# Prefetching the residual tiles for the final combine during the expert loop: buffer layout, load schedule and combine waits

A Trainium2 kernel in raw Bass, reviewed for correctness before it was run.

## The reference

~~~python
import numpy as np
import jax
import jax.numpy as jnp
def _softmax(x, axis=-1):
    return jax.nn.softmax(x, axis=axis)
def _gelu(x):
    return jax.nn.gelu(x, approximate=True)
def _silu(x):
    return jax.nn.silu(x)
def _sigmoid(x):
    return jax.nn.sigmoid(x)
def _layernorm(x, axis=-1, eps=1e-05):
    m = jnp.mean(x, axis=axis, keepdims=True)
    v = jnp.var(x, axis=axis, keepdims=True)
    return (x - m) / jnp.sqrt(v + eps)
def _scatter_add(tgt, idx, src, axis=0):
    return tgt.at[idx].add(src)
def _segment_sum(src, seg, n):
    return jax.ops.segment_sum(src, seg, n)
kernel_name = 'mk_gnn_ffn_d1_gnn_r8_4796fd'
def setup_inputs(seed: int=0):
    np.random.seed(seed)
    _w = jnp.asarray
    def _rec_inputs():
        import jax
        import jax.numpy as jnp
        _gk = jax.random.key(seed)
        x = -8.776e-05 + 1 * jax.random.normal(jax.random.fold_in(_gk, 1), (6250, 512), jnp.float32)
        src = jax.random.randint(jax.random.fold_in(_gk, 2), (100000,), 0, 6250, jnp.int32)
        dst = jax.random.randint(jax.random.fold_in(_gk, 3), (100000,), 0, 6250, jnp.int32)
        _o = jnp.argsort(dst, stable=True)
        src = src[_o]
        dst = dst[_o]
        return (x, src, dst)
    x, src, dst = _rec_inputs()
    def _L0_gnn_setup():
        import jax, jax.numpy as jnp
        import numpy as np
        N, E, D = (1250, 20000, 512)
        def _sage_layer(h, src, dst, W_self, W_neigh, b, n_nodes):
            agg = jax.ops.segment_sum(h[src], dst, num_segments=n_nodes)
            deg = jax.ops.segment_sum(jnp.ones_like(dst, dtype=h.dtype), dst, num_segments=n_nodes)
            h_neigh = agg / jnp.maximum(deg, 1.0)[:, None]
            return jax.nn.relu(h @ W_self + h_neigh @ W_neigh + b)
        key = jax.random.key(seed)
        ks = jax.random.split(key, 8)
        scale = 1.0 / np.sqrt(D)
        return {'feats': jax.random.normal(ks[0], (N, D), dtype=jnp.float32), 'src': jax.random.randint(ks[1], (E,), 0, N, dtype=jnp.int32), 'dst': jax.random.randint(ks[2], (E,), 0, N, dtype=jnp.int32), 'W_self1': jax.random.normal(ks[3], (D, D), dtype=jnp.float32) * scale, 'W_neigh1': jax.random.normal(ks[4], (D, D), dtype=jnp.float32) * scale, 'b1': jnp.zeros((D,), dtype=jnp.float32), 'W_self2': jax.random.normal(ks[5], (D, D), dtype=jnp.float32) * scale, 'W_neigh2': jax.random.normal(ks[6], (D, D), dtype=jnp.float32) * scale, 'b2': jnp.zeros((D,), dtype=jnp.float32)}
    _L0_gnn_all = _L0_gnn_setup()
    _L0_gnn_in = {k: v for k, v in _L0_gnn_all.items() if k in ('W_self1', 'W_neigh1', 'b1', 'W_self2', 'W_neigh2', 'b2')}
    del _L0_gnn_all
    def _L0_ffn_setup():
        import jax, jax.numpy as jnp
        import numpy as np
        EPS = 1e-05
        TOP_K = 2
        def _moe_forward(x, Wg, W1, b1, W2, b2, gamma, beta):
            B, S, D = x.shape
            xf = x.reshape(-1, D)
            logits = xf @ Wg
            topv, topi = jax.lax.top_k(logits, TOP_K)
            gate_w = jax.nn.softmax(topv, axis=-1)
            h = jax.nn.relu(jnp.einsum('td,edh->teh', xf, W1) + b1[None])
            y = jnp.einsum('teh,ehd->ted', h, W2) + b2[None]
            mu = jnp.mean(y, axis=-1, keepdims=True)
            var = jnp.mean((y - mu) ** 2, axis=-1, keepdims=True)
            y = (y - mu) / jnp.sqrt(var + EPS) * gamma[None] + beta[None]
            y_sel = jnp.take_along_axis(y, topi[:, :, None], axis=1)
            out = jnp.sum(gate_w[:, :, None] * y_sel, axis=1)
            return out.reshape(B, S, D)
        key = jax.random.key(seed)
        ks = jax.random.split(key, 8)
        B, S, D, H, E = (4, 256, 512, 512, 8)
        sd = lambda fan_in: 1.0 / np.sqrt(fan_in)
        x = jax.random.normal(ks[0], (B, S, D), dtype=jnp.float32)
        Wg = jax.random.uniform(ks[1], (D, E), jnp.float32, -sd(D), sd(D))
        W1 = jax.random.uniform(ks[2], (E, D, H), jnp.float32, -sd(D), sd(D))
        b1 = jax.random.uniform(ks[3], (E, H), jnp.float32, -sd(D), sd(D))
        W2 = jax.random.uniform(ks[4], (E, H, D), jnp.float32, -sd(H), sd(H))
        b2 = jax.random.uniform(ks[5], (E, D), jnp.float32, -sd(H), sd(H))
        gamma = jnp.ones((E, D), jnp.float32)
        beta = jnp.zeros((E, D), jnp.float32)
        return {'x': x, 'Wg': Wg, 'W1': W1, 'b1': b1, 'W2': W2, 'b2': b2, 'gamma': gamma, 'beta': beta}
    _L0_ffn_all = _L0_ffn_setup()
    _L0_ffn_in = {k: v for k, v in _L0_ffn_all.items() if k in ('Wg', 'W1', 'b1', 'W2', 'b2', 'gamma', 'beta')}
    del _L0_ffn_all
    return {'x': x, 'src': src, 'dst': dst, 'L0_gnn_W_self1': _L0_gnn_in['W_self1'], 'L0_gnn_W_neigh1': _L0_gnn_in['W_neigh1'], 'L0_gnn_b1': _L0_gnn_in['b1'], 'L0_gnn_W_self2': _L0_gnn_in['W_self2'], 'L0_gnn_W_neigh2': _L0_gnn_in['W_neigh2'], 'L0_gnn_b2': _L0_gnn_in['b2'], 'L0_ffn_Wg': _L0_ffn_in['Wg'], 'L0_ffn_W1': _L0_ffn_in['W1'], 'L0_ffn_b1': _L0_ffn_in['b1'], 'L0_ffn_W2': _L0_ffn_in['W2'], 'L0_ffn_b2': _L0_ffn_in['b2'], 'L0_ffn_gamma': _L0_ffn_in['gamma'], 'L0_ffn_beta': _L0_ffn_in['beta']}
def reference(x, src, dst, L0_gnn_W_self1, L0_gnn_W_neigh1, L0_gnn_b1, L0_gnn_W_self2, L0_gnn_W_neigh2, L0_gnn_b2, L0_ffn_Wg, L0_ffn_W1, L0_ffn_b1, L0_ffn_W2, L0_ffn_b2, L0_ffn_gamma, L0_ffn_beta):
    import jax
    import jax.numpy as jnp
    def _L0_gnn_ref(feats, src, dst, W_self1, W_neigh1, b1, W_self2, W_neigh2, b2):
        import jax, jax.numpy as jnp
        import numpy as np
        N, E, D = (1250, 20000, 512)
        def _sage_layer(h, src, dst, W_self, W_neigh, b, n_nodes):
            agg = jax.ops.segment_sum(h[src], dst, num_segments=n_nodes)
            deg = jax.ops.segment_sum(jnp.ones_like(dst, dtype=h.dtype), dst, num_segments=n_nodes)
            h_neigh = agg / jnp.maximum(deg, 1.0)[:, None]
            return jax.nn.relu(h @ W_self + h_neigh @ W_neigh + b)
        n_nodes = feats.shape[0]
        h = _sage_layer(feats, src, dst, W_self1, W_neigh1, b1, n_nodes)
        h = _sage_layer(h, src, dst, W_self2, W_neigh2, b2, n_nodes)
        return h
    def _L0_ffn_ref(x, Wg, W1, b1, W2, b2, gamma, beta):
        import jax, jax.numpy as jnp
        import numpy as np
        EPS = 1e-05
        TOP_K = 2
        def _moe_forward(x, Wg, W1, b1, W2, b2, gamma, beta):
            B, S, D = x.shape
            xf = x.reshape(-1, D)
            logits = xf @ Wg
            topv, topi = jax.lax.top_k(logits, TOP_K)
            gate_w = jax.nn.softmax(topv, axis=-1)
            h = jax.nn.relu(jnp.einsum('td,edh->teh', xf, W1) + b1[None])
            y = jnp.einsum('teh,ehd->ted', h, W2) + b2[None]
            mu = jnp.mean(y, axis=-1, keepdims=True)
            var = jnp.mean((y - mu) ** 2, axis=-1, keepdims=True)
            y = (y - mu) / jnp.sqrt(var + EPS) * gamma[None] + beta[None]
            y_sel = jnp.take_along_axis(y, topi[:, :, None], axis=1)
            out = jnp.sum(gate_w[:, :, None] * y_sel, axis=1)
            return out.reshape(B, S, D)
        return _moe_forward(x, Wg, W1, b1, W2, b2, gamma, beta)
    x = x + _L0_gnn_ref(_layernorm(x, axis=-1), src, dst, L0_gnn_W_self1, L0_gnn_W_neigh1, L0_gnn_b1, L0_gnn_W_self2, L0_gnn_W_neigh2, L0_gnn_b2)
    x = x + _L0_ffn_ref(_layernorm(x, axis=-1)[None], L0_ffn_Wg, L0_ffn_W1, L0_ffn_b1, L0_ffn_W2, L0_ffn_b2, L0_ffn_gamma, L0_ffn_beta)[0]
    return x
_drawn_inputs = setup_inputs
def setup_inputs(seed=0):
    import zlib
    import numpy as np
    out = dict(_drawn_inputs(seed))
    spreads = {'L0_gnn_b1': (0.0, 0.1),
     'L0_gnn_b2': (0.0, 0.1),
     'L0_ffn_gamma': (1.0, 0.2),
     'L0_ffn_beta': (0.0, 0.1)}
    factors = {}
    for name, (base, spread) in spreads.items():
        noise = np.random.default_rng([zlib.crc32(name.encode()), seed]).standard_normal(out[name].shape)
        drawn = base * np.exp(spread * noise) if base else spread * noise
        out[name] = jnp.asarray(drawn.astype(out[name].dtype))
    for name, factor in factors.items():
        out[name] = (out[name] * factor).astype(out[name].dtype)
    return out
~~~

## The kernel before

This version passed the check below.

Parts that the change does not touch are left out, as marked.

~~~python
from contextlib import ExitStack
import numpy as np
import concourse.bass as bass
from concourse import mybir
F32 = mybir.dt.float32
F32R = mybir.dt.float32r
I32 = mybir.dt.int32
U32 = mybir.dt.uint32
ALU = mybir.AluOpType
ACT = mybir.ActivationFunctionType
AX = mybir.AxisListType
P = 128
N, D, E = 6250, 512, 100000
NE = 8
KC = D // P
NT = -(-N // P)
LAST = N - P
EPS = 1e-5
PACK = 1024
ST = 17
RING = 6
EB, EP = 7, 112
ET = EB * EP
ETP = ET + ST
FAR = 1.0e6
CHUNKS = {0: 6, 6: 6, 12: 5}
SELW = 3
LN_ROWS = 4
LN_CH = -(-N // (P * LN_ROWS))
LN_BUF = 4
LN_LEFT = N - (LN_CH - 1) * P * LN_ROWS
assert 0 < LN_LEFT <= P
WSPLIT_AT = 6
REGION = (NT + 1) * P
YT = 2 * NT + NE + 1
TQ = YT + 1
CB = 7
def start_of(g):
    return min(g * P, LAST)
def build(nc, x, src, dst, w_self1, w_neigh1, b1, w_self2, w_neigh2, b2, Wg, W1, eb1, W2, eb2, gamma, beta, out):
    xn_d = nc.dram_tensor("xn_scratch", (N, D), F32, kind="Internal").ap()
    h1_d = nc.dram_tensor("h1_scratch", (N, D), F32, kind="Internal").ap()
    x2_d = nc.dram_tensor("x2_scratch", (N, D), F32, kind="Internal").ap()
    disp_d = nc.dram_tensor("dispatch_scratch", (NE * REGION, D), F32, kind="Internal").ap()
    y_d = nc.dram_tensor("expert_out_scratch", (YT * P, D), F32, kind="Internal").ap()
    with ExitStack() as ctx:
        def sem(name):
            return ctx.enter_context(nc.semaphore(name))
        def sbc(c, name, shape, dt=F32):
            return c.enter_context(nc.sbuf_tensor(name, shape, dt))
        def sb(name, shape, dt=F32):
            return sbc(ctx, name, shape, dt)
        ident = sb("ident", [P, P])
        upper = sb("upper", [P, P])
        row0 = sb("row0", [P, P])
        onesq = sb("onesq", [P, P])
        iota = sb("iota", [P, P])
        srcT = sb("srcT", [P, ETP], I32)
        dstT = sb("dstT", [P, ETP])
        start_col = sb("start_col", [P, NT + 1])
        iota_g = sb("iota_g", [P, 2, P])
        rdeg = sb("rdeg", [P, NT])
        zero2 = sb("zero2", [2, P], F32R)
        zero_row = sb("zero_row", [2, D], F32R)
        one2 = sb("one2", [2, P], F32R)
        ones_col = sb("ones_col", [P, 2], F32R)
        eps_col = sb("eps_col", [P, 1])
        rsel = sb("rsel", [2, 2])
# ... lines 69 to 92 left out
        run = sb("run", [P, NE])
        with ExitStack() as c1:
            ln_in = [sbc(c1, f"ln_in{i}", [P, LN_ROWS, D]) for i in range(LN_BUF)]
            ln_out = [sbc(c1, f"ln_out{i}", [P, LN_ROWS, D]) for i in range(LN_BUF)]
# ... lines 97 to 121 left out
        with ExitStack() as c2:
# ... lines 123 to 155 left out
            pos_c = sbc(c2, "pos_c", [P, 2 * NT, NE - 1])
            pos_s = sbc(c2, "pos_s", [P, 2 * NT])
            tcum = sbc(c2, "tcum", [1, NE + 1])
            tq_i = sbc(c2, "tq_i", [1, TQ], I32)
            tq = sbc(c2, "tq", [1, TQ])
            ti_c = rows[:, 4, 0:NE * NT].rearrange("p (e t) -> p e t", e=NE)
            t_cmp, t_val = (rows[0:1, i:i + 2, :].rearrange("p a d -> p (a d)")[:, 0:TQ * NE]
                            .rearrange("p (q e) -> p q e", e=NE) for i in (0, 2))
            t_e = sbc(c2, "t_e", [1, TQ])
            t_row = sbc(c2, "t_row", [1, TQ])
            ebase_i = sbc(c2, "ebase_i", [P, NE], I32)
            ebase = sbc(c2, "ebase", [P, NE])
            zrow = r_hi[:, 0, :].bitcast(F32)
        with ExitStack() as c3:
            m_x = sbc(c3, "m_x", [P, D])
            m_xT = sbc(c3, "m_xT", [P, 2, KC, P], F32R)
            m_h = sbc(c3, "m_h", [P, D])
            m_hT = sbc(c3, "m_hT", [P, 2, KC, P], F32R)
            m_n = sbc(c3, "m_n", [P, D])
            m_ng = sbc(c3, "m_ng", [P, D])
            m_y = sbc(c3, "m_y", [P, D])
            m_bst = sbc(c3, "m_bst", [P, 6])
            m_mv = sbc(c3, "m_mv", [P, 2])
            m_std = sbc(c3, "m_std", [P, 1])
            m_r = sbc(c3, "m_r", [P, 1])
            m_b = sbc(c3, "m_b", [P, 1])
            gam = sbc(c3, "gam", [P, 2, D])
            bet = sbc(c3, "bet", [P, 2, D])
        with ExitStack() as c4:
            c_y = sbc(c4, "c_y", [P, CB, 2, D])
            c_x = sbc(c4, "c_x", [P, CB, D])
            c_t = sbc(c4, "c_t", [P, CB, D])
            c_idx = sbc(c4, "c_idx", [P, CB, 2], I32)
        ps = ctx.enter_context(nc.psum_tensor("ps", [P, 8, 512], F32))
        aT_p, sT_p, dense_p, xT_p = (ps[:, i, :] for i in range(2, 6))
        lg_p, pre_p = ps[:, 6, 0:NE], ps[:, 7, 0:2 * NE]
        def agg_of(g):
            return ps[:, g % 2, :] if isinstance(g, int) else \
                ps[:, bass.ds(g % 2, 1), :].rearrange("p a d -> p (a d)")
        def deg_of(g):
            return ps[:, 6 + g % 2, 0:2] if isinstance(g, int) else \
                ps[:, bass.ds(g % 2 + 6, 1), 0:2].rearrange("p a d -> p (a d)")
        mxT_p, mh_p, mhT_p, my_p = (ps[:, i, :] for i in range(4))
        s_const = sem("s_const")
        s_constv = sem("s_constv")
        s_ln_in = [sem(f"s_ln_in{i}") for i in range(LN_BUF)]
        s_ln_st = sem("s_ln_st")
        s_ln_mv = sem("s_ln_mv")
        s_ln_std = sem("s_ln_std")
        s_ln_r = sem("s_ln_r")
        s_ln_b = sem("s_ln_b")
        s_ln_out = sem("s_ln_out")
        s_xn = [sem(f"s_xn{i}") for i in range(LN_BUF)]
        s_pad = sem("s_pad")
        s_edges = sem("s_edges")
        s_tab = sem("s_tab")
        s_tabT = sem("s_tabT")
        s_raw = sem("s_raw")
        s_brow = sem("s_brow")
        s_raw_p = sem("s_raw_p")
        s_brow_p = sem("s_brow_p")
        s_split = sem("s_split")
        s_wset = sem("s_wset")
        s_wg = sem("s_wg")
        s_whi = sem("s_whi")
        s_wlo = sem("s_wlo")
        s_bstep = sem("s_bstep")
        s_bset = sem("s_bset")
        s_passed = sem("s_passed")
        s_const2 = sem("s_const2")
        s_cv2 = sem("s_cv2")
        s_gate = sem("s_gate")
        s_place = sem("s_place")
        s_yzero = sem("s_yzero")
        names = ("iota idx idxx hi lo seg hix lox segx node rdeg0 rdeg evac aggT aggHi aggLo self selfT selfHi "
                 "selfLo selfUsed dense res store xt bst mv std rstd nmr xn2 xns xT xTc logit lg mx ix e01 mask pref "
                 "run prod pos posi scat").split()
        L = [{n: sem(f"s{l + 1}_{n}") for n in names if (n[:4] != "rdeg" if l else n not in
              ("xt bst mv std rstd nmr xn2 xns xT xTc logit lg mx ix e01 mask pref run prod pos "
               "posi scat").split())} for l in range(2)]
        s_rows = [sem(f"s_rows{k}") for k in range(ST)]
        L_rows = [s_rows + [sem(f"s{l + 1}_rows_loop")] for l in range(2)]
        s_cnt = sem("s_cnt")
        s_gexp = sem("s_gexp")
        s_zero = sem("s_zero")
        M = {n: sem(f"m_{n}") for n in ("x xT xHi xLo h relu hT hHi hLo y bst mv std r b norm gam out "
                                        "store aff").split()}
        s_cidx = sem("s_cidx")
        s_cy, CY0 = s_rows[0:CB], 2 * NT * 16
        s_cx = sem("s_cx")
        s_ct = sem("s_ct")
        s_cacc = sem("s_cacc")
        s_out = sem("s_out")
        CONST, CONSTV = 18, 11
        TAB_DONE = 26
        CNT_DONE = 27
        block = ctx.enter_context(nc.Block())
        def value(eng, cell, top):
            return eng.value_load(cell, min_val=0, max_val=top)
        def all_tiles(eng):
            return eng.value_load(tab_tiles[0:1, NE:NE + 1], min_val=2 * NT, max_val=YT - 1)
        def last_but_one(eng):
            return eng.value_load(tab_end[0:1, 0:1], min_val=2 * NT - 2, max_val=YT - 3)
        def weights_hi(act, n, par):
            act.wait_ge(s_raw, n * 32 + 32)
            for m in range(2):
                act.activation(wts[par][:, m, 0], w_raw[:, m], ACT.Copy).then_inc(s_whi, 1)
        def weights_lo(dve, n, par):
            for m in range(2):
                dve.wait_ge(s_whi, n * 2 + m + 1)
                dve.tensor_tensor(wts[par][:, m, 1], w_raw[:, m], wts[par][:, m, 0].bitcast(F32),
                                  ALU.subtract).then_inc(s_wlo, 1)
        def ln_part(t, c):
            return t[:] if c < LN_CH - 1 else t[0:LN_LEFT, 0:1]
        def ln_rows(c):
            return range(LN_ROWS if c < LN_CH - 1 else 1)
        def all_xn(eng):
            for i in range(LN_BUF):
                eng.wait_ge(s_xn[i], 16 * len(range(i, LN_CH, LN_BUF)))
        def biases(dve, n, par):
            dve.wait_ge(s_brow, n * 32 + 32)
            for m in range(2):
# ... lines 278 to 280 left out
                dve.tensor_scalar(bias_t[:], bias[par][:, m, :].bitcast(F32), rsel[:, 1:2], None,
                                  ALU.mult).then_inc(s_bstep, 1)
                dve.tensor_scalar(bias_u[:], bias_raw[:, m, :], rsel[:, 0:1], None, ALU.mult).then_inc(s_bstep, 1)
                dve.wait_ge(s_bstep, at + 3)
                dve.tensor_tensor(bias[par][:, m, :], bias_t[:], bias_u[:], ALU.add).then_inc(s_bstep, 1)
            dve.wait_ge(s_bstep, (n + 1) * 8)
            dve.sem_inc(s_wset, 1)
# ... lines 288 to 290 left out
        def within(v, top):
            return v if isinstance(v, int) else v.with_bounds(min_val=0, max_val=top)
        def layer(eng, step, hooks, table, opening=None, tail=None, loop_end=None):
            back = max([d for fs in hooks.values() for _, d in fs] + [0])
            def tile(g):
                def cell(t, i):
                    return t[0:1, i:i + 1] if isinstance(g, int) else t[0:1, bass.ds(i, 1)]
                packed = value(eng, cell(table, g if table is tab_tile else g + 1), ET * PACK + ET)
                t0, n = within(packed // PACK, ET), within(packed % PACK, ET)
# ... lines 300 to 327 left out
        def free_at(g, k):
# ... lines 329 to 332 left out
            return g * ST + (RING + min(k - (ST % RING - 1), 0))
        def rows_at(t, n):
            return t[start_of(n):start_of(n) + P, :] if isinstance(n, int) else t[bass.ds(n * P, P), :]
        @block.sync
        def _(sp):
# ... lines 338 to 376 left out
            for l, own, res_d, res in ((0, xn_d, h1_d, h_t), (1, h1_d, x2_d, x2_t)):
                S = L[l]
# ... lines 379 to 383 left out
                def load_tile(n):
                    if not (isinstance(n, int) and n == 0):
                        alone(sp, S["selfT"], n)
                        sp.wait_ge(S["self"], n * 16)
                    elif l == 1:
                        sp.wait_ge(L[0]["selfT"], NT)
                    sp.dma_start(self_t[:], rows_at(own, n)).then_inc(S["self"], 16)
                    if l == 1:
                        if not (isinstance(n, int) and n == 0):
                            sp.wait_ge(S["res"], n)
                            sp.wait_ge(S["xt"], n * 16)
                        sp.dma_start(x_t[:], rows_at(x, n)).then_inc(S["xt"], 16)
                def store_tile(n):
                    sp.wait_ge(S["res"], n + 1)
                    if isinstance(n, int):
                        sp.wait_ge(S["store"], 16 * n)
                    sp.dma_start(rows_at(res_d, n), res[:]).then_inc(S["store"], 16)
                load_tile(0)
                with sp.Fori(0, NT - 2) as n:
                    load_tile(n + 1)
                    store_tile(n)
                if l == 1:
                    load_set(3, W1[1], W2[1], eb1[1:2], eb2[1:2])
                load_tile(NT - 1)
                sp.wait_ge(S["res"], NT - 1)
                sp.dma_start(res_d[(NT - 2) * P:(NT - 1) * P, :], res[:]).then_inc(S["store"], 16)
                store_tile(NT - 1)
            sp.wait_ge(L[1]["scat"], 32 * NT)
            sp.wait_ge(s_cnt, 2)
            for e in range(NE):
                r = value(sp, tab_rows[0:1, e:e + 1], (NE - 1) * REGION + NT * P)
                sp.dma_start(disp_d[bass.ds(r, P), :], zrow).then_inc(s_zero, 16)
            sp.wait_ge(s_zero, 16 * NE)
            sp.wait_ge(s_cnt, CNT_DONE)
            def load_x(q):
                row = value(sp, tab_row[0:1, q:q + 1] if isinstance(q, int) else tab_row[0:1, bass.ds(q, 1)],
                            NE * REGION - P)
                if not (isinstance(q, int) and q == 0):
                    sp.wait_ge(M["xT"], q)
                sp.dma_start(m_x[:], disp_d[bass.ds(row, P), :]).then_inc(M["x"], 16)
            def store_y(q):
                alone(sp, M["out"], q + 2)
                sp.dma_start(y_d[q * P:(q + 1) * P, :] if isinstance(q, int) else y_d[bass.ds(q * P, P), :],
                             m_y[:]).then_inc(M["store"], 16)
            qT = all_tiles(sp)
            load_x(0)
            load_x(1)
            load_x(2)
            with sp.Fori(2, qT) as q:
                load_x(q + 1)
                store_y(q - 2)
            qe = last_but_one(sp)
            store_y(qe)
            store_y(qe + 1)
            alone(sp, M["store"], qT * 16)
            alone(sp, M["xLo"], qT + 1)
            sp.wait_ge(s_wset, NE + 2)
            def combine_loads(a):
                for j in range(CB):
                    n = a * CB + j
                    if not (isinstance(a, int) and a == 0):
                        alone(sp, s_ct, n - CB + 1)
                    sp.dma_start(c_x[:, j, :], rows_at(x2_d, n)).then_inc(s_cx, 16)
            def combine_stores(a):
                for j in range(CB):
                    n = a * CB + j
                    sp.wait_ge(s_cacc, n + 1)
                    if isinstance(n, int) and n == NT - 1:
                        sp.wait_ge(s_out, 16 * n)
                    sp.dma_start(rows_at(out, n), c_t[:, j, :]).then_inc(s_out, 16)
            combine_loads(0)
            with sp.Fori(0, NT // CB - 2) as a:
                combine_stores(a)
                combine_loads(a + 1)
            combine_stores(NT // CB - 2)
            combine_loads(NT // CB - 1)
            combine_stores(NT // CB - 1)
            sp.wait_ge(s_out, 16 * NT)
        @block.gpsimd
        def _(pool):
            k = [0]
            def did(ins, wait=False):
                k[0] += 1
                ins.then_inc(s_const, 1)
                if wait:
                    pool.wait_ge(s_const, k[0])
            pool.memset(ed_i[:, 1, EB - 1, :], int(FAR)).then_inc(s_pad, 1)
            pool.memset(ed_i[:, 0, EB - 1, :], 0).then_inc(s_pad, 1)
            did(pool.iota(iota_i[:], pattern=[[1, P]], base=0, channel_multiplier=0))
            did(pool.iota(thr_i[:], pattern=[[P, NT]], base=0, channel_multiplier=0))
            did(pool.iota(tid_i[:], pattern=[[EP, EB]], base=0, channel_multiplier=1))
            did(pool.iota(rseli[:], pattern=[[1, 2]], base=0, channel_multiplier=1))
            did(pool.memset(eps_col[:], EPS))
            did(pool.memset(zero2[:].bitcast(F32), 0.0))
            did(pool.memset(one2[:].bitcast(F32), 1.0))
            did(pool.memset(ones_col[:].bitcast(F32), 1.0))
            did(pool.memset(onesq[:], 1.0))
            did(pool.memset(row0[:], 0.0), wait=True)
            did(pool.memset(row0[0:1, :], 1.0))
            did(pool.memset(ident[:], 0.0), wait=True)
            did(pool.affine_select(out=ident[:], in_=ident[:], compare_op=ALU.not_equal, fill=1.0, base=0,
                                   pattern=[[-1, P]], channel_multiplier=1))
            did(pool.memset(upper[:], 1.0), wait=True)
            did(pool.affine_select(out=upper[:], in_=upper[:], compare_op=ALU.is_ge, fill=0.0, base=-1,
                                   pattern=[[1, P]], channel_multiplier=-1))
            did(pool.memset(srcT[:, ET:ETP], 0))
            did(pool.memset(dstT[:, ET:ETP], FAR))
            did(pool.memset(zero_row[:].bitcast(F32), 0.0))
            assert k[0] == CONST
            def split_set(n, par):
# ... lines 494 to 496 left out
                for m in range(2):
# ... lines 498 to 503 left out
                    pool.tensor_scalar(bias_t[:], bias[par][:, m, :].bitcast(F32), rsel[:, 1:2], None,
                                       ALU.mult).then_inc(s_split, 1)
                    pool.tensor_scalar(bias_u[:], bias_raw[:, m, :], rsel[:, 0:1], None,
                                       ALU.mult).then_inc(s_split, 1)
                    alone(pool, s_split, base + (5 * m + 5))
                    pool.tensor_tensor(bias[par][:, m, :], bias_t[:], bias_u[:], ALU.add) \
                        .then_inc(s_wset if m else s_bset, 1)
                    if not m:
                        alone(pool, s_bset, n - 3)
            pool.wait_ge(s_tab, TAB_DONE)
# ... lines 514 to 517 left out
            for l, rows_d in ((0, xn_d), (1, h1_d)):
                S = L[l]
                if l == 1:
                    pool.wait_ge(L[0]["store"], 16 * NT)
                def gather(k, g, x, t):
# ... lines 523 to 525 left out
                    if k == ST:
                        alone(pool, S["lox"], x + 1)
                        pool.tensor_copy(idx[:, k:k + 1], srcT[:, bass.ds(t, 1)]).then_inc(S["idxx"], 1)
                        alone(pool, S["idxx"], x + 1)
                    pool.indirect_dma_start(
# ... lines 531 to 558 left out
            with pool.Fori(qT, YT) as j:
                pool.dma_start(y_d[bass.ds(j * P, P), :], zrow).then_inc(s_yzero, 16)
            rest = pool.value_load(tab_end[0:1, 1:2], min_val=1, max_val=YT - 2 * NT)
            alone(pool, s_yzero, rest * 16)
# ... lines 563 to 574 left out
            alone(pool, M["xLo"], qT + 1)
            pool.wait_ge(s_place, 4)
            def combine_gathers(a):
                for j in range(CB):
# ... lines 579 to 582 left out
                    pool.tensor_copy(c_idx[:, j, :], posi[:, n, :] if isinstance(n, int) else
                                     posi[:, bass.ds(n, 1), :].rearrange("p a j -> p (a j)")).then_inc(s_cidx, 1)
                    alone(pool, s_cidx, n + 1)
                    for i in range(2):
# ... lines 587 to 593 left out
        def _(act):
# ... lines 595 to 617 left out
            for l in range(2):
                S = L[l]
# ... lines 620 to 643 left out
                def evac(g):
# ... lines 645 to 648 left out
                    act.activation(agg_s[:], agg_of(g), ACT.Identity,
                                   scale=rdeg[:, g:g + 1] if isinstance(g, int) else
                                   rdeg[:, bass.ds(g, 1)]).then_inc(S["evac"], 1)
                def self_hi(n):
                    act.wait_ge(S["selfT"], n + 1)
# ... lines 654 to 728 left out
        def _(dve):
            kv = [0]
            def didv(ins, wait=False):
                kv[0] += 1
                ins.then_inc(s_constv, 1)
# ... lines 734 to 739 left out
            didv(dve.tensor_scalar(rsel[:, 1:2], rseli[:, 1:2], -2.0, 3.0, ALU.mult, ALU.add))
            didv(dve.tensor_copy(thr[:], thr_i[:]), wait=True)
            didv(dve.memset(thr[:, NT - 1:NT], float(LAST)), wait=True)
            didv(dve.tensor_scalar(thr_hi[:], thr[:], float(P), None, ALU.add))
            didv(dve.tensor_copy(start_col[:, 0:NT], thr[:]))
            didv(dve.tensor_copy(start_col[:, NT:NT + 1], thr[:, 0:1]))
            didv(dve.memset(tab_next[:], 0))
            didv(dve.memset(top2[:], 0.0), wait=True)
            assert kv[0] == CONSTV
            kt = [0]
            def t(ins, wait=True):
                kt[0] += 1
                ins.then_inc(s_tab, 1)
# ... lines 753 to 766 left out
            def ln_scale(c):
# ... lines 768 to 773 left out
                dve.scalar_tensor_tensor(out=b, in0=ln_part(ln_mv[c % 2], c)[:, :, 0], scalar=-1.0,
                                         in1=r, op0=ALU.mult, op1=ALU.mult).then_inc(s_ln_b, 1)
            def tables():
                dve.wait_ge(s_edges, 96)
                t(dve.tensor_copy(ed_f[:, 0], ed_i[:, 0]), wait=False)
                t(dve.tensor_copy(ed_f[:, 1], ed_i[:, 1]))
                t(dve.tensor_reduce(out=t_max[:], in_=ed_f[:, 1], axis=AX.X, op=ALU.max), wait=False)
                t(dve.tensor_reduce(out=t_min[:], in_=ed_f[:, 1], axis=AX.X, op=ALU.min))
                over_g = lambda a: a.unsqueeze(1).to_broadcast([EP, NT, EB])
# ... lines 783 to 791 left out
            def tables2():
                dve.wait_ge(s_tabT, 1)
                t(dve.tensor_reduce(out=first_g[:], in_=ps[0:NT, 4, 0:EP], axis=AX.X, op=ALU.min), wait=False)
                t(dve.tensor_reduce(out=end_g[:], in_=ps[0:NT, 4, P:P + EP], axis=AX.X, op=ALU.max))
                t(dve.tensor_tensor(span_g[:], end_g[:], first_g[:], ALU.subtract))
                t(dve.tensor_scalar(n_g2[:], span_g[:], -float(ST), 0.0, ALU.add, ALU.max))
                dve.wait_ge(s_tabT, 2)
                for j in range(2):
                    dstl = srcT if j == 0 else dstT
                    t(dve.tensor_copy(dstl[:, 0:4 * EP], ps[:, 2 * j, 0:4 * EP]), wait=False)
                    t(dve.tensor_copy(dstl[:, 4 * EP:ET], ps[:, 2 * j + 1, 0:3 * EP]), wait=False)
                dve.wait_ge(s_tabT, 3)
                t(dve.tensor_copy(tab_extra[:], ps[0:1, 5, 0:NT + 1]), wait=False)
                t(dve.tensor_copy(f_row[:], ps[0:1, 5, P:P + NT]), wait=False)
                t(dve.tensor_copy(n_row[:, 0:NT], ps[0:1, 5, 2 * P:2 * P + NT]))
                t(dve.scalar_tensor_tensor(out=tab_tile[:], in0=f_row[:], scalar=float(PACK), in1=n_row[:, 0:NT],
                                           op0=ALU.mult, op1=ALU.add), wait=False)
                t(dve.tensor_scalar(tab_next[:, 0:1], f_row[:, 0:1], float(PACK), None, ALU.mult), wait=False)
                t(dve.scalar_tensor_tensor(out=tab_next[:, 1:NT], in0=f_row[:, 1:NT], scalar=float(PACK),
                                           in1=n_row[:, 0:NT - 1], op0=ALU.mult, op1=ALU.add), wait=False)
                t(dve.tensor_copy(tab_next[:, NT:NT + 1], n_row[:, NT - 1:NT]))
                assert kt[0] == TAB_DONE
# ... lines 814 to 826 left out
            for l in range(2):
                S = L[l]
# ... lines 829 to 849 left out
                def tile_iota(g):
                    dve.tensor_scalar(of_tile(g), iota[:], start_col[:, g:g + 1] if isinstance(g, int) else
                                      start_col[:, bass.ds(g, 1)], None, ALU.add).then_inc(S["iota"], 1)
                def next_iota(g):
                    dve.wait_ge(S["lo"], g * ST + ST)
# ... lines 855 to 894 left out
                def residual(n):
# ... lines 896 to 899 left out
                    dve.scalar_tensor_tensor(out=x2_t[:], in0=dense_p, scalar=0.0, in1=x_t[:], op0=ALU.max,
                                             op1=ALU.add).then_inc(S["res"], 1)
                def stats(n):
                    dve.wait_ge(S["res"], n + 1)
# ... lines 904 to 910 left out
                def offset(n):
                    dve.wait_ge(S["rstd"], n + 1)
                    dve.scalar_tensor_tensor(out=nmr[:], in0=mv[:, 0:1], scalar=-1.0, in1=rstd[:],
                                             op0=ALU.mult, op1=ALU.mult).then_inc(S["nmr"], 1)
                def logits(n):
                    dve.wait_ge(S["logit"], n + 1)
# ... lines 917 to 934 left out
                def places(n):
                    dve.wait_ge(S["pref"], n + 1)
                    dve.tensor_tensor(prod[:], mask[:], pre_p[:, 0:NE].unsqueeze(1).to_broadcast([P, 2, NE]),
                                      ALU.mult).then_inc(S["prod"], 1)
                    dve.tensor_copy(run[:], pre_p[:, NE:2 * NE]).then_inc(S["run"], 1)
                def of_node(n):
                    return posf[:, n, :] if isinstance(n, int) else posf[:, bass.ds(n, 1), :].rearrange("p a j -> p (a j)")
                def positions(n):
                    dve.wait_ge(S["prod"], n + 1)
                    dve.tensor_reduce(out=of_node(n), in_=prod[:], axis=AX.X, op=ALU.add).then_inc(S["pos"], 1)
                def scatter_to(n):
                    dve.wait_ge(S["pos"], n + 1)
# ... lines 947 to 992 left out
            for i, ins in enumerate((
# ... lines 994 to 1000 left out
                    lambda: dve.tensor_tensor(posi[:].rearrange("p n j -> p (n j)"), pos_s[:],
                                              posf[:].rearrange("p n j -> p (n j)"), ALU.add))):
                ins().then_inc(s_place, 1)
                dve.wait_ge(s_place, i + 1)
            def x_lo(q):
                dve.wait_ge(M["xHi"], q + 1)
# ... lines 1007 to 1019 left out
            def m_scales(q):
# ... lines 1021 to 1023 left out
                dve.scalar_tensor_tensor(out=m_b[:], in0=m_mv[:, 0:1], scalar=-1.0, in1=m_r[:],
                                         op0=ALU.mult, op1=ALU.mult).then_inc(M["b"], 1)
            def m_affine(q, e):
                alone(dve, s_wset, e + 3)
                at = lambda t: t[:, bass.ds(e % 2, 1), :].rearrange("p a d -> p (a d)")
                dve.wait_ge(M["norm"], q + 1)
                dve.tensor_tensor(m_ng[:], m_n[:], at(gam), ALU.mult).then_inc(M["gam"], 1)
                dve.wait_ge(M["gam"], q + 1)
                dve.wait_ge(M["store"], q * 16)
                dve.tensor_tensor(m_y[:], m_ng[:], at(bet), ALU.add).then_inc(M["out"], 1)
            def expert_before(q):
                cell = tab_use[0:1, q:q + 1] if isinstance(q, int) else tab_use[0:1, bass.ds(q, 1)]
                return within(value(dve, cell, (PACK + 1) * NE) % PACK, NE - 1)
            dve.sem_inc(M["out"], 1)
            qT = all_tiles(dve)
            weights_lo(dve, 3, 1)
            biases(dve, 3, 1)
            x_lo(0)
            dve.wait_ge(M["aff"], 64)
            def tile_m(q):
                if not isinstance(q, int) or q >= 2:
                    e = expert_before(q - 1)
                    m_stats(q - 2)
                if not isinstance(q, int) or q >= 1:
                    h_lo(q - 1)
                if not isinstance(q, int) or q >= 2:
                    m_scales(q - 2)
                    m_affine(q - 2, e)
                x_lo(q + 1)
            for q in range(3):
                tile_m(q)
            with dve.Fori(3, qT) as q:
                tile_m(q)
            qe = last_but_one(dve)
            for i in range(2):
                q = qe + i
                e = expert_before(q + 1)
                m_stats(q)
                if i == 0:
                    h_lo(qe + 1)
                m_scales(q)
                m_affine(q, e)
            dve.wait_ge(s_gexp, 1)
            dve.tensor_scalar(gate_d[:], gate_e[:], 1.0, None, ALU.add).then_inc(s_gate, 1)
            dve.wait_ge(s_gate, 1)
            dve.reciprocal(gate[:, 0, :], gate_d[:]).then_inc(s_gate, 1)
            dve.wait_ge(s_gate, 2)
            dve.tensor_tensor(gate[:, 1, :], gate_e[:], gate[:, 0, :], ALU.mult).then_inc(s_gate, 1)
            dve.wait_ge(s_gate, 3)
            def combine(a):
                for j in range(CB):
                    n = a * CB + j
                    w = [gate[:, i, n:n + 1] if isinstance(n, int) else gate[:, i, bass.ds(n, 1)] for i in range(2)]
                    dve.wait_ge(s_cy[j], 32 * a + (32 + CY0))
                    if j == 0:
                        dve.wait_ge(s_cx, 16 * CB * a + 16 * CB)
                    if not (isinstance(a, int) and a == 0):
                        dve.wait_ge(s_out, 16 * (n - CB + 1))
                    dve.scalar_tensor_tensor(out=c_t[:, j, :], in0=c_y[:, j, 0, :], scalar=w[0],
                                             in1=c_x[:, j, :], op0=ALU.mult, op1=ALU.add).then_inc(s_ct, 1)
                    dve.wait_ge(s_ct, n + 1)
                    dve.scalar_tensor_tensor(out=c_t[:, j, :], in0=c_y[:, j, 1, :], scalar=w[1],
                                             in1=c_t[:, j, :], op0=ALU.mult, op1=ALU.add).then_inc(s_cacc, 1)
            combine(0)
            with dve.Fori(1, NT // CB) as a:
                combine(a)
        @block.tensor
        def _(pe):
            pe.wait_ge(s_const, CONST)
            pe.wait_ge(s_tab, 11)
            pe.transpose(ps[0:NT, 4, 0:EP], first_c[:], ident[0:EP, 0:EP])
            pe.transpose(ps[0:NT, 4, P:P + EP], end_c[:], ident[0:EP, 0:EP]).then_inc(s_tabT, 1)
            for j in range(2):
                for b in range(EB):
                    i = pe.transpose(ps[:, 2 * j + b // 4, (b % 4) * EP:(b % 4 + 1) * EP], ed_f[:, j, b, :],
                                     ident[0:EP, 0:EP])
            i.then_inc(s_tabT, 1)
            pe.wait_ge(s_tab, 15)
            pe.matmul(ps[0:1, 5, 0:NT + 1], n_g2[:, 0:1], upper[0:NT, 0:NT + 1], start=True, stop=True)
            pe.matmul(ps[0:1, 5, 2 * P:2 * P + NT], n_g2[:, 0:1], ident[0:NT, 0:NT], start=True, stop=True)
            pe.matmul(ps[0:1, 5, P:P + NT], first_g[:, 0:1], ident[0:NT, 0:NT], start=True, stop=True) \
                .then_inc(s_tabT, 1)
            def product(out_ap, w, lhs, chunks, stop):
                for k in chunks:
                    for a, b in ((0, 0), (1, 0), (0, 1)):
                        i = pe.matmul(out_ap, lhs[:, a, k, :], w[:, b, k, :], start=False,
                                      stop=stop and k == chunks[-1] and (a, b) == (0, 1))
                return i
            pe.wait_ge(s_tab, TAB_DONE)
            for l in range(2):
                S = L[l]
                pe.sem_inc(S["seg"], RING)
                pe.sem_inc(S["segx"], 1)
                def opening(g, t0):
                    if not (isinstance(g, int) and g < 2):
                        pe.wait_ge(S["evac"], g - 1)
                    pe.matmul(agg_of(g), zero2[:], zero_row[:], start=True, stop=False)
                    if l == 0:
                        pe.matmul(deg_of(g), zero2[:], zero_row[:, 0:2], start=True, stop=False)
                def sums(k, g, x, t):
                    a = ring(k)
# ... lines 1125 to 1128 left out
                    if l == 0:
                        pe.matmul(deg_of(g), sel[:, a, :], ones_col[:], start=False, stop=False)
                    pe.matmul(agg_of(g), sel[:, a, :], r_hi[:, a, :], start=False, stop=False)
                    pe.matmul(agg_of(g), sel[:, a, :], r_lo[:, a, :], start=False, stop=False) \
                        .then_inc(S["seg"] if k < ST else S["segx"], 1)
                def closing(g):
                    if l == 0:
                        pe.matmul(deg_of(g), zero2[:], zero_row[:, 0:2], start=False, stop=True)
                    pe.matmul(agg_of(g), zero2[:], zero_row[:], start=False, stop=True).then_inc(S["node"], 1)
                def self_t_t(n):
                    pe.wait_ge(S["self"], n * 16 + 16)
# ... lines 1140 to 1200 left out
            def mm1(q, w):
                pe.wait_ge(M["relu"], q)
                pe.matmul(mh_p, one2[:], w[1][:, 0, :], start=True, stop=False)
                pe.wait_ge(M["xLo"], q + 1)
                product(mh_p, w[0][:, 0], m_xT, range(KC), True).then_inc(M["h"], 1)
            def h_t_m(q):
                pe.wait_ge(M["relu"], q + 1)
# ... lines 1208 to 1211 left out
            def mm2(q, w):
                pe.wait_ge(M["norm"], q)
                pe.matmul(my_p, one2[:], w[1][:, 1, :], start=True, stop=False)
                pe.wait_ge(M["hLo"], q + 1)
                product(my_p, w[0][:, 1], m_hT, range(KC), True).then_inc(M["y"], 1)
            def weights_of(e):
                par = e % 2
# ... lines 1219 to 1244 left out
_INS = ['x', 'src', 'dst', 'L0_gnn_W_self1', 'L0_gnn_W_neigh1', 'L0_gnn_b1', 'L0_gnn_W_self2', 'L0_gnn_W_neigh2',
        'L0_gnn_b2', 'L0_ffn_Wg', 'L0_ffn_W1', 'L0_ffn_b1', 'L0_ffn_W2', 'L0_ffn_b2', 'L0_ffn_gamma', 'L0_ffn_beta']
def kernel(**inputs):
# ... lines 1248 to 1251 left out
    for name in _INS:
        a = np.ascontiguousarray(inputs[name])
        arrays[f"in_{name}"] = a
        args.append(nc.dram_tensor(f"in_{name}", a.shape, mybir.dt.from_np(a.dtype), kind="ExternalInput").ap())
    args.append(nc.dram_tensor("out_0", (N, D), F32, kind="ExternalOutput").ap())
# ... lines 1257 to 1260 left out
~~~

## The change

The combine phase at the end adds gated expert outputs to the `x2_d` tiles. It used to load those tiles seven at a time, with no load running ahead of the combine. The change enlarges `c_x` to 21 slots and places it last in its scratch region. The sync queue then loads the first three groups inside the expert loop, one tile per trip. The remaining four groups reuse the slots as a ring under a new semaphore, `s_cx2`, with the later combine trips unrolled in Python.

~~~diff
--- before.py
+++ after.py
@@ -34,8 +34,9 @@
 REGION = (NT + 1) * P
 YT = 2 * NT + NE + 1
 TQ = YT + 1
 CB = 7
+PRE = 3
 def start_of(g):
     return min(g * P, LAST)
 def build(nc, x, src, dst, w_self1, w_neigh1, b1, w_self2, w_neigh2, b2, Wg, W1, eb1, W2, eb2, gamma, beta, out):
     xn_d = nc.dram_tensor("xn_scratch", (N, D), F32, kind="Internal").ap()
@@ -182,11 +183,11 @@
             gam = sbc(c3, "gam", [P, 2, D])
             bet = sbc(c3, "bet", [P, 2, D])
         with ExitStack() as c4:
             c_y = sbc(c4, "c_y", [P, CB, 2, D])
-            c_x = sbc(c4, "c_x", [P, CB, D])
             c_t = sbc(c4, "c_t", [P, CB, D])
             c_idx = sbc(c4, "c_idx", [P, CB, 2], I32)
+            c_x = sbc(c4, "c_x", [P, CB * PRE, D])
         ps = ctx.enter_context(nc.psum_tensor("ps", [P, 8, 512], F32))
         aT_p, sT_p, dense_p, xT_p = (ps[:, i, :] for i in range(2, 6))
         lg_p, pre_p = ps[:, 6, 0:NE], ps[:, 7, 0:2 * NE]
         def agg_of(g):
@@ -242,8 +243,9 @@
                                         "store aff").split()}
         s_cidx = sem("s_cidx")
         s_cy, CY0 = s_rows[0:CB], 2 * NT * 16
         s_cx = sem("s_cx")
+        s_cx2 = sem("s_cx2")
         s_ct = sem("s_ct")
         s_cacc = sem("s_cacc")
         s_out = sem("s_out")
         CONST, CONSTV = 18, 11
@@ -428,9 +430,15 @@
             qT = all_tiles(sp)
             load_x(0)
             load_x(1)
             load_x(2)
-            with sp.Fori(2, qT) as q:
+            sp.wait_ge(s_place, 4)
+            with sp.Fori(2, CB * PRE + 2) as q:
+                load_x(q + 1)
+                store_y(q - 2)
+                sp.dma_start(c_x[:, bass.ds(q - 2, 1), :].rearrange("p a d -> p (a d)"),
+                             rows_at(x2_d, q - 2)).then_inc(s_cx, 16)
+            with sp.Fori(CB * PRE + 2, qT) as q:
                 load_x(q + 1)
                 store_y(q - 2)
             qe = last_but_one(sp)
             store_y(qe)
@@ -440,25 +448,23 @@
             sp.wait_ge(s_wset, NE + 2)
             def combine_loads(a):
                 for j in range(CB):
                     n = a * CB + j
-                    if not (isinstance(a, int) and a == 0):
-                        alone(sp, s_ct, n - CB + 1)
-                    sp.dma_start(c_x[:, j, :], rows_at(x2_d, n)).then_inc(s_cx, 16)
+                    sp.wait_ge(s_ct, n - CB * PRE + 1)
+                    sp.dma_start(c_x[:, n % (CB * PRE), :], rows_at(x2_d, n)).then_inc(s_cx2, 16)
             def combine_stores(a):
                 for j in range(CB):
                     n = a * CB + j
                     sp.wait_ge(s_cacc, n + 1)
                     if isinstance(n, int) and n == NT - 1:
                         sp.wait_ge(s_out, 16 * n)
                     sp.dma_start(rows_at(out, n), c_t[:, j, :]).then_inc(s_out, 16)
-            combine_loads(0)
-            with sp.Fori(0, NT // CB - 2) as a:
+            for a in range(NT // CB):
                 combine_stores(a)
-                combine_loads(a + 1)
-            combine_stores(NT // CB - 2)
-            combine_loads(NT // CB - 1)
-            combine_stores(NT // CB - 1)
+                if a + PRE < NT // CB:
+                    if a > 0:
+                        sp.wait_ge(s_cx2, 16 * CB * a)
+                    combine_loads(a + PRE)
             sp.wait_ge(s_out, 16 * NT)
         @block.gpsimd
         def _(pool):
             k = [0]
@@ -1069,25 +1075,32 @@
             dve.reciprocal(gate[:, 0, :], gate_d[:]).then_inc(s_gate, 1)
             dve.wait_ge(s_gate, 2)
             dve.tensor_tensor(gate[:, 1, :], gate_e[:], gate[:, 0, :], ALU.mult).then_inc(s_gate, 1)
             dve.wait_ge(s_gate, 3)
-            def combine(a):
+            def combine(a, ahead):
                 for j in range(CB):
                     n = a * CB + j
                     w = [gate[:, i, n:n + 1] if isinstance(n, int) else gate[:, i, bass.ds(n, 1)] for i in range(2)]
                     dve.wait_ge(s_cy[j], 32 * a + (32 + CY0))
-                    if j == 0:
-                        dve.wait_ge(s_cx, 16 * CB * a + 16 * CB)
+                    if j == 0 and ahead:
+                        dve.wait_ge(s_cx, 16 * CB * PRE)
+                    elif j == 0:
+                        dve.wait_ge(s_cx2, 16 * CB * a - 16 * CB * (PRE - 1))
                     if not (isinstance(a, int) and a == 0):
                         dve.wait_ge(s_out, 16 * (n - CB + 1))
                     dve.scalar_tensor_tensor(out=c_t[:, j, :], in0=c_y[:, j, 0, :], scalar=w[0],
-                                             in1=c_x[:, j, :], op0=ALU.mult, op1=ALU.add).then_inc(s_ct, 1)
+                                             in1=x2_of(n if ahead else n % (CB * PRE)), op0=ALU.mult, op1=ALU.add).then_inc(s_ct, 1)
                     dve.wait_ge(s_ct, n + 1)
                     dve.scalar_tensor_tensor(out=c_t[:, j, :], in0=c_y[:, j, 1, :], scalar=w[1],
                                              in1=c_t[:, j, :], op0=ALU.mult, op1=ALU.add).then_inc(s_cacc, 1)
-            combine(0)
-            with dve.Fori(1, NT // CB) as a:
-                combine(a)
+            def x2_of(slot):
+                return c_x[:, slot, :] if isinstance(slot, int) else \
+                    c_x[:, bass.ds(slot, 1), :].rearrange("p a d -> p (a d)")
+            combine(0, True)
+            with dve.Fori(1, PRE) as a:
+                combine(a, True)
+            for a in range(PRE, NT // CB):
+                combine(a, False)
         @block.tensor
         def _(pe):
             pe.wait_ge(s_const, CONST)
             pe.wait_ge(s_tab, 11)
~~~

## The check

The check is the build for the chip, then a run in the instruction-level simulator with its race detector on. The run must end, and the outputs must be finite and agree with the reference within bounds. The ways it can end:

A. it passes
B. a data race: two accesses to the same memory (SBUF, PSUM or DRAM) that nothing orders, a PSUM bank conflict among them
C. a semaphore race: a wait that different increments can meet, or an increment or clear that is not ordered with a wait and can change what the wait sees
D. deadlock or hang: instructions wait on each other for ever, whether the build finds the cycle, the simulator stops, or the run times out
E. NaN or inf turns up in an output or on the way
F. wrong values: finite, but they differ from the reference by more than the check allows
G. a read of memory that was never written or still holds another tile's data, or an access out of bounds
H. the build refuses the kernel: no space, an operand or instruction that the hardware rules do not allow, or a check of the builder such as low-precision accumulation
I. the chip stops the program with an error

## The review, before the run

Constants: `NT` = 49, `CB` = 7, `NT // CB` = 7, `PRE` = 3, so `c_x` has 21 slots. `qT` lies between 98 and 106.

**Overlay of `c_x` (highest risk).** The scratch regions c1 to c4 share one base, and `c_x` is now written while c3 is live.
- c3 takes about 26 KiB per partition: 18 KiB for `m_x` through `m_y`, 8 KiB for `gam` and `bet`, and a few small columns.
- In c4, `c_y` takes 28 KiB, `c_t` 14 KiB and `c_idx` 56 bytes. `c_x` therefore starts just above 42 KiB and ends near 84 KiB, clear of c3. The old order would have put it at 28 KiB.

`c_x` does cover late parts of c2.
- `pos_c` and `pos_s`, which lie above the end of `c_x`, end with the four placement instructions, and `sp.wait_ge(s_place, 4)` is behind them anyway.
- The count tables, also outside `c_x`, end before `sp.wait_ge(s_cnt, CNT_DONE)`.
- Scatter sources end before `sp.wait_ge(L[1]["scat"], 32 * NT)`.
- The sync queue's own reads of `zrow`, which lies below `c_x`, end at `sp.wait_ge(s_zero, 16 * NE)`.

Pool's `zrow` reads, counted by `s_yzero`, have no direct wait on sync. The prefetch of trip 2 follows `store_y(0)`, which needs `m_affine(0)`. That comes after `dve.wait_ge(M["aff"], 64)`. If pool issues those affine loads after its `s_yzero` wait, the chain closes. The issuing lines are hidden.

The last `x2_t` store is the other hidden link. No visible sync line waits for `L[1]["store"]` to reach 784. The earlier version needed some ordering for it too, because it read the last `x2_d` tile in the combine.

**DRAM reads of `x2_d`.** The prefetch reads tiles 0 to 20. `store_tile(NT - 1)` waits for 16·48, so those stores have landed. Tile 48 is loaded only after `combine_stores(3)`.

**Expert loop split.** The first loop runs q = 2..22, giving `load_x` 3..23, `store_y` 0..20 and slots 0..20. The second runs 23..qT−1. Together they issue the same loads and stores as before. `qT` ≥ 98 means neither loop is empty.

**`s_cx`.** 21 loads give 336. Vector waits for `16 * CB * PRE` = 336, the full total, so partial completions cannot satisfy it. This matches the Trainium skill's DMA page ("DMA: Bandwidth & Descriptors"), where only the full count proves the data landed.

**`s_cx2`.** Groups 3 to 6 add 112 each. Vector waits for 112, 224, 336 and 448. Sync waits for `16 * CB * a` before issuing another group, so two groups never mix on the semaphore.

**Slot reuse.** Tile n goes to slot n % 21 after `s_ct` ≥ n − 20, the increment of the instruction that read tile n − 21. The older slot write is ordered too, since vector had already waited for its load.

**Progress.** Groups 0 to 2 need no combine-phase load. Group 3 loads after stores of group 0, group 4 after group 1, and so on. Sync never waits for a group whose load is still behind it. `s_place` completes before vector's `x_lo(0)`, so the new early wait cannot form a cycle.

**`c_t`, `c_y`, `s_out`.** Waits are unchanged. `c_t` moves to 28–42 KiB, still outside c3. The tile 47/48 overlap in `out` keeps its 16·48 wait.

**Indices and numerics.** In the dynamic combine loop a is 1 or 2, so the slot is at most 20. Later groups use Python integers. The arithmetic is unchanged.

**Space and build.** Visible and inferred persistent buffers come to roughly 115 KiB, mostly weights. Adding 84 KiB gives about 199 of the roughly 208 KiB the skill's page "SBUF — State Buffer" calls usable. The margin is small but positive. The DMA now has a register-held SBUF destination and DRAM source together. Nothing shown forbids that.

Least trust: the overlay of `c_x` on c2 during the first expert trips, because part of its ordering is in hidden lines.

A 70%, B 11%, C 3%, D 3%, E 1%, F 2%, G 2%, H 7%, I 1%

Forecast: A

## The result

The version failed with a semaphore race.

~~~text
SemaphoreRace: DVE (I-8586) waits for semaphore $252 s_out >= 16, which can be met by SP (I-507) (incremented it to 16) and also by SP (I-519) (incremented it to 112): on hardware the wait may pass after either.
~~~

## The repair

A later version passed the same check. Against the failing version:

~~~diff
--- before.py
+++ after.py
@@ -241,19 +241,20 @@
         s_zero = sem("s_zero")
         M = {n: sem(f"m_{n}") for n in ("x xT xHi xLo h relu hT hHi hLo y bst mv std r b norm gam out "
                                         "store aff").split()}
         s_cidx = sem("s_cidx")
         s_cy, CY0 = s_rows[0:CB], 2 * NT * 16
         s_cx = sem("s_cx")
         s_cx2 = sem("s_cx2")
         s_ct = sem("s_ct")
         s_cacc = sem("s_cacc")
-        s_out = sem("s_out")
+        s_out = (s_ln_in + s_xn)[0:CB]
+        OUT0 = [16 * len(range(i % LN_BUF, LN_CH, LN_BUF)) for i in range(CB)]
         CONST, CONSTV = 18, 11
         TAB_DONE = 26
         CNT_DONE = 27
         block = ctx.enter_context(nc.Block())
         def value(eng, cell, top):
             return eng.value_load(cell, min_val=0, max_val=top)
         def all_tiles(eng):
             return eng.value_load(tab_tiles[0:1, NE:NE + 1], min_val=2 * NT, max_val=YT - 1)
         def last_but_one(eng):
@@ -449,28 +450,29 @@
             def combine_loads(a):
                 for j in range(CB):
                     n = a * CB + j
                     sp.wait_ge(s_ct, n - CB * PRE + 1)
                     sp.dma_start(c_x[:, n % (CB * PRE), :], rows_at(x2_d, n)).then_inc(s_cx2, 16)
             def combine_stores(a):
                 for j in range(CB):
                     n = a * CB + j
                     sp.wait_ge(s_cacc, n + 1)
-                    if isinstance(n, int) and n == NT - 1:
-                        sp.wait_ge(s_out, 16 * n)
-                    sp.dma_start(rows_at(out, n), c_t[:, j, :]).then_inc(s_out, 16)
+                    if n == NT - 1:
+                        sp.wait_ge(s_out[j - 1], OUT0[j - 1] + 16 * (a + 1))
+                    sp.dma_start(rows_at(out, n), c_t[:, j, :]).then_inc(s_out[j], 16)
             for a in range(NT // CB):
                 combine_stores(a)
                 if a + PRE < NT // CB:
                     if a > 0:
                         sp.wait_ge(s_cx2, 16 * CB * a)
                     combine_loads(a + PRE)
-            sp.wait_ge(s_out, 16 * NT)
+            for j in range(CB):
+                sp.wait_ge(s_out[j], OUT0[j] + 16 * (NT // CB))
         @block.gpsimd
         def _(pool):
             k = [0]
             def did(ins, wait=False):
                 k[0] += 1
                 ins.then_inc(s_const, 1)
                 if wait:
                     pool.wait_ge(s_const, k[0])
             pool.memset(ed_i[:, 1, EB - 1, :], int(FAR)).then_inc(s_pad, 1)
@@ -1080,19 +1082,19 @@
                 for j in range(CB):
                     n = a * CB + j
                     w = [gate[:, i, n:n + 1] if isinstance(n, int) else gate[:, i, bass.ds(n, 1)] for i in range(2)]
                     dve.wait_ge(s_cy[j], 32 * a + (32 + CY0))
                     if j == 0 and ahead:
                         dve.wait_ge(s_cx, 16 * CB * PRE)
                     elif j == 0:
                         dve.wait_ge(s_cx2, 16 * CB * a - 16 * CB * (PRE - 1))
                     if not (isinstance(a, int) and a == 0):
-                        dve.wait_ge(s_out, 16 * (n - CB + 1))
+                        dve.wait_ge(s_out[j], 16 * a + OUT0[j])
                     dve.scalar_tensor_tensor(out=c_t[:, j, :], in0=c_y[:, j, 0, :], scalar=w[0],
                                              in1=x2_of(n if ahead else n % (CB * PRE)), op0=ALU.mult, op1=ALU.add).then_inc(s_ct, 1)
                     dve.wait_ge(s_ct, n + 1)
                     dve.scalar_tensor_tensor(out=c_t[:, j, :], in0=c_y[:, j, 1, :], scalar=w[1],
                                              in1=c_t[:, j, :], op0=ALU.mult, op1=ALU.add).then_inc(s_cacc, 1)
             def x2_of(slot):
                 return c_x[:, slot, :] if isinstance(slot, int) else \
                     c_x[:, bass.ds(slot, 1), :].rearrange("p a d -> p (a d)")
             combine(0, True)
~~~

## Why

**The fault.** All stores of the combine increment one semaphore: `sp.dma_start(rows_at(out, n), c_t[:, j, :]).then_inc(s_out, 16)`. Vector guards the reuse of one `c_t` slot with a partial count of it: `dve.wait_ge(s_out, 16 * (n - CB + 1))`.

With `CB` = 7, the count 16 belongs to n = 7, which is a = 1, j = 0. There vector is about to overwrite `c_t[:, 0, :]` and needs the store of tile 0 to be finished.

The stores of tiles 0 to 6 wait only for `s_cacc` ≥ 1 to 7, and vector makes all those increments before it reaches tile 7. Sync can therefore have all seven stores in flight at once. The store of tile 7 needs `s_cacc` ≥ 8, so 7 · 16 = 112 is the most `s_out` can hold at that wait. The message names these two ends: the first store (to 16) and the seventh (to 112).

A store raises the semaphore in parts, one per DMA engine. Three fast engines that finish their share of seven stores add 21, which passes 16 while other engines still read tile 0 from `c_t`.

**Why it surfaced now.** Both lines stood in the version that passed. What the change removed is a wait in front of the second. Before, a group's first tile waited with `dve.wait_ge(s_cx, 16 * CB * a + 16 * CB)`. For a = 1 that is 224, reached only when the loads of tiles 7 to 13 are complete. Sync issued those loads behind `combine_stores(0)` on the same queue. The Trainium skill's page "DMA: Bandwidth & Descriptors" says a completion increment lands only after every earlier write of that engine. These transfers span 128 partitions and so use all 16 engines, so a full count for those loads implies that the seven stores had landed, and the `s_out` wait was already met.

Now groups 1 and 2 wait for `dve.wait_ge(s_cx, 16 * CB * PRE)`, whose loads were issued in the expert loop, before any combine store. Group 3 waits for loads issued behind `combine_stores(0)` only, yet needs a store of group 2. Loading ahead took away the cover.

**The repair.** `s_out = (s_ln_in + s_xn)[0:CB]` gives each `c_t` slot its own semaphore. `.then_inc(s_out[j], 16)` and `dve.wait_ge(s_out[j], 16 * a + OUT0[j])` use it. The next store of slot j needs `s_cacc` ≥ n + 1, which vector reaches only after that wait, so one store at most is in flight per semaphore and each wait asks for the full count. This is a cure, not a silencing.

`OUT0` is the count left from the layernorm phase: `LN_CH` = 13 and `LN_BUF` = 4 give 64, 48, 48, 48, 64, 48, 48. The wait before tile 48 now asks for the store of tile 47, the only tile it overlaps in `out` (rows 6122 to 6143). That wait and the seven final waits merely follow the split. Dropping `isinstance(n, int)` is tidying, since `n` is always an integer in the unrolled loop.

**Not settled.** No run shows that the checker credits queue order between loads and stores; the sync stores were also unrolled in the same change. Reusing old semaphores is probably due to the limit of the 256 on the core, of which some are reserved, as `s_out` was already `$252`; that is an inference.

## On a chip

Yes, it can do harm: vector could overwrite `c_t[:, 0, :]` with tile 7 while the store of tile 0 is still reading it, leaving wrong rows in `out` with no error. This rests on the Trainium skill's DMA page, which describes two transfers in flight on one semaphore filling each other's count, and on the code; no chip run is shown.

## The review in hindsight

The review missed the fault at "**`c_t`, `c_y`, `s_out`.** Waits are unchanged." It took an unchanged line for an unchanged guarantee and did not ask what made that line safe before.

The `s_cx` paragraph already held the right test: the count awaited must be the full total, "so partial completions cannot satisfy it". Applied to `s_out`, the test fails at once. At n = 7 the wait asks for 16 while up to 112 can be arriving from seven stores.

The diff showed the lost cover as well. The removed `dve.wait_ge(s_cx, 16 * CB * a + 16 * CB)` was met by loads queued behind the previous group's stores, and its replacement for groups 1 and 2 is met by loads from the expert loop. Both lines are printed. The `s_cx2` paragraph checked that two groups never mix on that semaphore, but the same question was not put to the stores. C was given 3%.

The checks of the counts of `s_cx` and `s_cx2` agree with the code, and nothing in the later run contradicts the overlay and progress arguments.

## What to carry to other kernels

When a change starts loads earlier, list every other wait that stood behind the old load wait, and check that each one still holds alone. A wait for a partial count of a semaphore shared by several DMAs in flight does not by itself prove that a particular one has landed. Check that each such wait asks for the full total of the increments that can have been issued by then, or that the later DMAs were issued only after a wait for that count, or that an earlier wait of the same engine already implies that those DMAs had landed; a semaphore per buffer slot helps where at most one DMA per slot can be in flight, and that too has to be checked. An untouched wait line deserves a fresh count whenever the waits before it in program order have changed.
